# A change to a kernel

A Trainium2 kernel in Tile for eight cores. Each change is traced through the code before it is run; then its result is given, and at the end why.

## The inputs

From the reference program:

~~~python
kernel_name = 'mk_hybrid_d1_jaxref_r4_895a68'
~~~

The reference program's inputs, by name, type and shape, before any split over the cores:

~~~text
L0_attn_a_x: bfloat16 [2, 2048, 256]
L0_attn_a_wq: bfloat16 [256, 256]
L0_attn_a_wk: bfloat16 [256, 256]
L0_attn_a_wv: bfloat16 [256, 256]
L0_attn_a_wo: bfloat16 [256, 256]
L0_attn_b_Wqk: bfloat16 [256, 512]
L0_attn_b_bqk: bfloat16 [512]
L0_attn_b_Wgate: bfloat16 [256, 16]
L0_attn_b_bgate: bfloat16 [16]
L0_attn_b_Wproj: bfloat16 [256, 256]
L0_attn_b_bproj: bfloat16 [256]
L0_ffn_gate_w: bfloat16 [8, 256]
L0_ffn_w1: bfloat16 [8, 256, 256]
L0_ffn_w2: bfloat16 [8, 256, 256]
~~~

## The kernel

This version passes the check below. Parts that the changes do not touch are left out, as marked.

~~~python
import numpy as np
import ml_dtypes
from concourse import mybir
import concourse.bass as bass
from concourse.replica_groups import (
    CoreAddress,
    get_dma_mask_from_physical,
    logical_to_physical_core_id,
)
F32 = mybir.dt.float32
F16 = mybir.dt.float16
BF = mybir.dt.bfloat16
A = mybir.AluOpType
AF = mybir.ActivationFunctionType
AX = mybir.AxisListType
G8 = [list(range(8))]
NEG = -1e30
WIN = [256, 128, 64, 32, 16, 8]
# ... lines 19 to 26 stand in the diff
for _b in SBANK:
    _s = _o
    for _h in _b:
        SOFF[_h] = _o
        _o += SCOL[_h]
    SLEN.append((_s, _o - _s))
STOT = _o
PBLK = [(0, 2), (0, 1), (0, 0)] + [(h, d) for h in range(1, NH) for d in (1, 0)]
# ... lines 35 to 40 left out
STAGE = 4
# ... lines 42 to 104 left out
def kernel(tc, ins, outs):
    nc = tc.nc
    V, S, PE, GP = nc.vector, nc.scalar, nc.tensor, nc.gpsimd
# ... lines 108 to 123 left out
    with tc.sbuf_pool(name="const", bufs=1) as C, tc.sbuf_pool(name="mp", bufs=1) as MP, \
            tc.psum_pool(name="ps", bufs=1) as Q:
        NB = {"A": 4, "B": 2, "T": 2}
        def ps(tag, shape, dt=F32):
            return Q.tile(shape, dt, name=tag, bufs=NB[tag])
        xin = C.tile([128, 4, 256], BF, name="xin")
        xr = ins["L0_attn_a_x"].rearrange("o (t p) d -> p (o t) d", p=128)
# ... lines 131 to 135 left out
        nc.scalar.dma_start(out=wkv[:, :, 0:256], in_=ins["L0_attn_a_wk"].rearrange("(k p) n -> p k n", p=128))
        nc.sync.dma_start(out=wkv[:, :, 256:512], in_=ins["L0_attn_a_wv"].rearrange("(k p) n -> p k n", p=128))
        wq = C.tile([128, 2, 256], BF, name="wq")
        nc.sync.dma_start(out=wq[:], in_=ins["L0_attn_a_wq"].rearrange("(k p) n -> p k n", p=128))
# ... lines 140 to 144 left out
        nc.sync.dma_start(out=ew[:, 0], in_=ins["L0_ffn_w1"].rearrange("o (k p) n -> p (o k) n", p=128))
        nc.sync.dma_start(out=ew[:, 1], in_=ins["L0_ffn_w2"].rearrange("o (k p) n -> p (o k) n", p=128))
        wo = C.tile([128, 2, 256], BF, name="wo")
        nc.sync.dma_start(out=wo[:], in_=ins["L0_attn_a_wo"].rearrange("(k p) n -> p k n", p=128))
        gw = C.tile([8, 256], BF, name="gw")
        nc.sync.dma_start(out=gw[:], in_=ins["L0_ffn_gate_w"][:, :])
        wqk = C.tile([128, 2, 512], BF, name="wqk")
        nc.sync.dma_start(out=wqk[:], in_=ins["L0_attn_b_Wqk"].rearrange("(k p) n -> p k n", p=128))
        wg = C.tile([128, 2, 16], BF, name="wg")
        nc.sync.dma_start(out=wg[:], in_=ins["L0_attn_b_Wgate"].rearrange("(k p) n -> p k n", p=128))
        wp = C.tile([128, 2, 256], BF, name="wp")
        nc.sync.dma_start(out=wp[:], in_=ins["L0_attn_b_Wproj"].rearrange("(k p) n -> p k n", p=128))
        bqkT = C.tile([128, 4], BF, name="bqkT")
        nc.sync.dma_start(out=bqkT[:], in_=ins["L0_attn_b_bqk"].rearrange("(k p) -> p k", p=128))
        bk_bc = C.tile([128, 96], BF, name="bk_bc")
        nc.sync.dma_start(out=bk_bc[:], in_=ins["L0_attn_b_bqk"][256:352].partition_broadcast(128))
        bg_bc = C.tile([128, 16], BF, name="bg_bc")
# ... lines 162 to 174 stand in the diff
        for tab, til in ((cb, cbt), (cb2, cb2t), (cf, cft)):
            off = 0
            for k in tab:
                K[k] = til[:, off:off + tab[k].shape[1]]
                off += tab[k].shape[1]
        ident = K["ident"]
        expd = K["expd"].rearrange("p (a b) -> p a b", a=5)
        offm = pct[:, 16:32]
        mhalf = C.tile([128, 2], F32, name="mhalf")
        V.memset(mhalf[:], -0.5)
        jk = C.tile([128, 512], BF, name="jk")
        V.memset(jk[:], 0.0)
        wT = C.tile([128, 8, 2, 2, 256], BF, name="wT")
        gT = C.tile([128, 2, 8], BF, name="gT")
        allr = [C.tile([128, 8, 256], BF, name="allr%d" % t) for t in range(4)]
# ... lines 190 to 201 stand in the diff
        jmask = C.tile([128, JT], F16, name="jmask")
        def warm(n):
            junk = ps("A", [128, 512])
            for _ in range(n):
                PE.matmul(junk[:], lhsT=jk[:, 0:128], rhs=jk[:], start=True, stop=True, skip_group_check=True)
        def consts(k):
            if k == 0:
                for t in range(3):
                    GP.memset(allr[t][:].rearrange("p a b -> p (a b)"), 0.0)
            elif k == 1:
                GP.memset(allr[3][:].rearrange("p a b -> p (a b)"), 0.0)
# ... lines 213 to 224 stand in the diff
                GP.tensor_copy(mS0[:], K["maskS"])
                for h in range(NH):
                    c = SOFF[h]
                    GP.tensor_scalar(mS0[:, c:c + WIN[h] - 1], K["maskS"][:, c:c + WIN[h] - 1], pct[:, 8:9], None, op0=A.add)
                GP.tensor_copy(mS1[:, 127:SCOL[0]], K["maskS"][:, 127:SCOL[0]])
                GP.tensor_scalar(mS1[:, 0:127], K["maskS"][:, 0:127], pct[:, 8:9], None, op0=A.add)
        def evac(i, o, src):
            if i % 2 == 0:
                V.tensor_copy(o, src)
            else:
                S.activation(o, src, AF.Copy)
# ... lines 236 to 239 left out
        MS = {EN.PE, EN.DVE, EN.Activation, EN.Pool}
        class LN:
            def __init__(self, pool, src, order, xT, tag):
                self.P, self.src, self.order, self.xT, self.tag = pool, src, order, xT, tag
                self.mv, self.rs = {}, {}
            def pair(self, q):
                return self.order[2 * q:2 * q + 2]
# ... lines 247 to 251 left out
            def fin(self, q):
# ... lines 253 to 256 left out
                V.tensor_scalar(lv[:], mv[:, :, 1], 1e-5, None, op0=A.add)
                rs = self.P.tile([128, 2], F32, name="rs" + self.tag, bufs=2)
                self.rs[q] = rs
                return GP.tensor_tensor(rs[:], lv[:], mhalf[:], op=A.pow)
# ... lines 261 to 264 left out
            def norm(self, q):
                self.xnorm(q)
                self.xtr(q)
            def xnorm(self, q):
                self.xn = {}
                for i, t in enumerate(self.pair(q)):
                    xn = self.P.tile([128, 256], BF, name="xn" + self.tag, bufs=4)
                    V.tensor_scalar(xn[:], self.src[:, t], self.mv[q][:, i, 0:1], self.rs[q][:, i:i + 1],
                                    op0=A.subtract, op1=A.mult)
                    self.xn[i] = xn
            def xtr(self, q, e=(1, 0)):
                for i, t in enumerate(self.pair(q)):
                    pt = ps("T", [128, 2, 128], BF)
                    for d in range(2):
                        PE.transpose(pt[:, d], self.xn[i][:, d * 128:(d + 1) * 128], ident)
                    evac(e[i], self.xT[:, :, t * 128:(t + 1) * 128], pt[:])
        thr0 = K["thp"][:, 0:1]
        preo = K["thp"][:, 1:1 + ROUNDS]
        class Moe:
            def __init__(self, src, order):
                P = MP
                self.src, self.order = src, order
                self.xT = P.tile([128, 2, 512], BF, name="xTm")
                self.ln = LN(P, src, order, self.xT, "m")
                for n, sh, dt in (("lg", [128, 4, 8], F32), ("ex", [128, 4, 8], F32), ("gg", [128, 4, 8, 8], F32),
                                  ("rk", [128, 4, 8], F32), ("pr", [128, 4, 8], F32), ("sp", [128, 4, 8], F32),
                                  ("k0", [128, 4, 8], F32), ("uns", [128, 4, 8], F32), ("key", [128, 8, 4], F32)):
                    setattr(self, n, P.tile(sh, dt, name=n))
                self.keyt = self.key[:].rearrange("p e t -> p t e")
# ... lines 294 to 320 stand in the diff
                    for fh in range(2):
                        PE.matmul(py[:, t], lhsT=self.hT[:, e, fh, (hf * 2 + t) * 128:(hf * 2 + t + 1) * 128],
                                  rhs=wT[:, e, 1, fh], start=(fh == 0), stop=(fh == 1))
                self.ny += 1
                if self.ny in YD:
                    V.tensor_copy(self.y[:, e, hf * 2:hf * 2 + 2], py[:])
                else:
                    S.activation(self.y[:, e, hf * 2:hf * 2 + 2], py[:], AF.Copy)
            def logits(self, q):
                if self.pl is None:
                    self.pl = ps("B", [128, 4, 8])
                for t in self.ln.pair(q):
                    for d in range(2):
                        PE.matmul(self.pl[:, t], lhsT=self.xT[:, d, t * 128:(t + 1) * 128], rhs=gT[:, d], start=(d == 0), stop=(d == 1),
                                  skip_group_check=True)
            def gate(self):
                P = MP
                lg, ex, pr, gg = self.lg[:], self.ex[:], self.pr[:], self.gg[:]
                mx = P.tile([128, 4], F32, name="mx")
# ... lines 340 to 345 stand in the diff
                V.tensor_tensor(g4, g4, K["tie"].unsqueeze(1).to_broadcast([128, 4, 64]), op=A.is_gt)
                gf = gg.rearrange("p t e j -> p (t e) j")
                V.tensor_reduce(self.rk[:].rearrange("p t e -> p (t e)"), gf, axis=AX.X, op=A.add)
                sm = P.tile([128, 4], F32, name="sm")
                V.tensor_reduce(sm[:], ex, axis=AX.X, op=A.add)
                V.reciprocal(sm[:], sm[:])
                V.tensor_tensor(pr, ex, sm[:].unsqueeze(2).to_broadcast([128, 4, 8]), op=A.mult)
                V.tensor_tensor(gg, gg, pr.unsqueeze(2).to_broadcast([128, 4, 8, 8]), op=A.mult)
                V.scalar_tensor_tensor(self.k0[:], pr, -1.0, self.rk[:], op0=A.add, op1=A.subtract)
# ... lines 355 to 365 stand in the diff
                hT, y = self.hT, self.y
                self.gate()
                rv = P.tile([128, 8, 4], F32, name="rv")
                with tc.collective(replica_groups=G8, shared_outs=[rv[:]], sems=1) as cc:
                    inc = cc.remote_dma_broadcast_einops(rv[:], key[:], remote_sem=cc.sems[0],
                                                         rearrange="R p S t -> S p R t")
                    cc.wait_inc(cc.sems[0], inc, acquire=[rv[:]])
                if self is M1:
                    consts(3)
                self.go(NPRE)
                vals = ps("B", [128, 512])
                rvx = P.tile([128, 4, 8, JT], F32, name="rvx")
                for c4 in range(4):
                    V.tensor_copy(rvx[:, c4], rv[:, :, c4].unsqueeze(2).to_broadcast([128, 8, JT]))
                    PE.matmul(vals[:, c4 * 128:(c4 + 1) * 128], lhsT=rvx[:, c4].rearrange("p r j -> p (r j)"),
# ... lines 381 to 384 left out
                for r in range(ROUNDS):
                    cnt = P.tile([128, 1], F16, name="cnt", bufs=2)
                    V.tensor_scalar(msk[:], vals[:], thr if r == 0 else thr[:], 0.0, op0=A.is_ge, op1=A.add, accum_out=cnt[:])
                    pre = P.tile([128, 1], F32, name="pre", bufs=2)
                    V.tensor_tensor(pre[:], preo[:, r:r + 1], thr if r == 0 else thr[:], op=A.add)
                    self.go(3)
                    pc2 = ps("B", [128, JT])
                    PE.matmul(pc2[:], lhsT=cnt[:].to_broadcast([128, 128]), rhs=jmask[:], start=True, stop=True)
                    ge = P.tile([128, JT], F32, name="ge", bufs=2)
                    idx = P.tile([128, 1], F32, name="idx", bufs=2)
                    V.tensor_scalar(ge[:], pc2[:], CAP, 0.0, op0=A.is_ge, op1=A.add, accum_out=idx[:])
                    thr = P.tile([128, 1], F32, name="thr", bufs=2)
                    V.scalar_tensor_tensor(thr[:], idx[:], step, pre[:], op0=A.mult, op1=A.add)
                    step = step / (JT + 1)
                tsend = P.tile([128, 4], F32, name="tsend")
                V.tensor_copy(tsend[:], thr[:].to_broadcast([128, 4]))
                self.go(32)
                tall = P.tile([128, 8, 4], F32, name="tall")
                with tc.collective(replica_groups=G8, shared_outs=[tall[:]], sems=1) as cc:
                    inc = cc.remote_dma_broadcast_einops(tall[:], tsend[:], remote_sem=cc.sems[0],
                                                         repeat="R p t -> S p R t")
                    cc.wait_inc(cc.sems[0], inc, acquire=[tall[:]])
                dum = P.tile([128, 1], F32, name="dum")
                S.activation(dum[:], hT[:, 7, 1, 0:1], AF.Exp)
                scf = P.tile([128, 4, 8], F32, name="scf")
                sc = P.tile([128, 4, 8], BF, name="sc")
                V.tensor_tensor(scf[:], keyt, tall[:, :, 0].unsqueeze(1).to_broadcast([128, 4, 8]), op=A.is_ge)
                V.tensor_tensor(sc[:], scf[:], pr[:], op=A.mult)
                dgs = {}
                for i in (0, 1, 3, 2):
                    dg = P.tile([128, 128, 8], BF, name="dg%d" % i)
                    (GP if i == 3 else V).tensor_tensor(dg[:], id8[:], sc[:, tord[i]].unsqueeze(1).to_broadcast([128, 128, 8]), op=A.mult)
                    dgs[i] = dg
                for i, t in enumerate(tord):
                    pc = ps("B", [128, 256])
                    for e in range(8):
                        PE.matmul(pc[:], lhsT=dgs[i][:, :, e], rhs=y[:, e, t], start=(e == 0), stop=(e == 7))
                    done(i, t, pc)
        M1 = Moe(x1, (0, 1, 2, 3)) if STAGE >= 2 else None
        with tc.sbuf_pool(name="sa", bufs=1) as P:
            xT = P.tile([128, 2, 512], BF, name="xT")
# ... lines 426 to 437 left out
            bm2 = K["bmask"].unsqueeze(1).to_broadcast([128, 2, 136])
            caus4 = K["causal"].unsqueeze(1).to_broadcast([128, 4, 128])
            nc4 = K["ncaus"].unsqueeze(1).to_broadcast([128, 4, 128])
            pks, pqs, ams, ots, pos, ptos = {}, {}, {}, {}, {}, {}
            ln = LN(P, xin, (0, 1, 2, 3), xT, "a")
            def kvmm(t):
                pk = ps("A", [128, 512])
                for d in range(2):
                    PE.matmul(pk[:], lhsT=xT[:, d, t * 128:(t + 1) * 128], rhs=wkv[:, d], start=(d == 0), stop=(d == 1))
                pks[t] = pk
            kvr = {}
            def kv_act(t):
                src = pks[t][:, 0:256]
                r = P.tile([128, 256], F32, name="fr256", bufs=2)
                S.activation(r[:], src, AF.Relu, scale=-1.0)
                e = P.tile([128, 256], F32, name="fe256", bufs=2)
                S.activation(e[:], r[:], AF.Exp, scale=-1.0)
# ... lines 455 to 459 left out
            def kv_dve(t):
                if t != 1:
                    V.tensor_copy(vaug[:, t, :, 0:16], pks[t][:, 256:512].rearrange("p (h e) -> p h e", h=16))
                V.scalar_tensor_tensor(ktok[:, t], pks[t][:, 0:256], 1.0, kvr[t][:], op0=A.add, op1=A.max)
            def kvouter(dst, t, first, last):
                for hf in range(2):
                    PE.matmul(dst[:, hf], lhsT=ktok[:, t, hf * 128:(hf + 1) * 128],
                              rhs=vaug[:, t, hf * 8:(hf + 1) * 8].rearrange("p h e -> p (h e)"),
                              start=(first and hf == 0), stop=(last and hf == 1), skip_group_check=True)
            def qmm(hf):
                pq = ps("A", [128, 512])
                for d in range(2):
                    PE.matmul(pq[:], lhsT=wq[:, d, hf * 128:(hf + 1) * 128], rhs=xT[:, d], start=(d == 0), stop=(d == 1))
                pqs[hf] = pq
            qes = {}
            def qexp(hf):
                r = P.tile([128, 512], F32, name="fr512", bufs=2)
                S.activation(r[:], pqs[hf][:], AF.Relu, scale=-1.0)
                e = P.tile([128, 512], F32, name="fe512", bufs=2)
                S.activation(e[:], r[:], AF.Exp, scale=-1.0)
                qes[hf] = e
            def qfm(hf):
                V.scalar_tensor_tensor(qT[:, hf], pqs[hf][:], 1.0, qes[hf][:], op0=A.add, op1=A.max)
                qv = qT[:, hf].rearrange("p (c t) -> p c t", c=4)
                V.tensor_scalar(qp[:, hf, :, 0], qv, K["par"][:, 0:1], None, op0=A.mult)
                S.activation(qp[:, hf, :, 1], qv, AF.Copy, scale=K["par"][:, 1:2])
            def ktr():
                ptk = ps("T", [128, 2, 512], BF)
                for hf in range(2):
                    for t in range(4):
                        PE.transpose(ptk[:, hf, t * 128:(t + 1) * 128], ktok[:, t, hf * 128:(hf + 1) * 128], ident)
                for hf in range(2):
                    S.activation(kT[:, hf], ptk[:, hf], AF.Copy)
            cum = ps("B", [128, 2, 136])
            def cumstep(t):
                kvouter(cum, t, t == 0, t == 2)
                V.tensor_tensor(sx[:, t], cum[:], bm2, op=A.mult)
            def prefix():
                V.tensor_tensor(pw[:], allc[:].rearrange("p r f -> p f r"),
                                pct[:, 0:8].unsqueeze(1).to_broadcast([128, 34, 8]), op=A.mult)
                V.tensor_reduce(pref[:], pw[:], axis=AX.X, op=A.add)
                for hf in range(2):
                    V.tensor_tensor(px[:, hf], pref[:, hf * 17:(hf + 1) * 17].unsqueeze(1).to_broadcast([128, 8, 17]),
                                    K["bmask"].rearrange("p (h e) -> p h e", h=8), op=A.mult)
            def scores(c, dv):
                pas = {}
                for g in (1, 3, 2, 0):
                    pas[g] = ps("A", [128, 4, 128])
                    if g not in dv:
                        PE.matmul(pas[g][:], lhsT=ident, rhs=nc4, start=True, stop=False, skip_group_check=True)
                for g in (1, 0, 3, 2):
                    pA, dve = pas[g], g in dv
                    for hf in range(2):
                        PE.matmul(pA[:, 2 * hf:2 * hf + 2].rearrange("p a b -> p (a b)"),
# ... lines 514 to 517 left out
                    if dve:
                        V.tensor_tensor(a[:], pA[:], caus4, op=A.mult)
                    else:
                        S.activation(a[:], pA[:], AF.Relu)
                    ams[c, g] = a
            def numer(c):
                po = ps("B", [128, 272])
                for h in range(16):
                    hf, g, par = h // 8, (h % 8) // 2, h % 2
                    PE.matmul(po[:, h * 17:(h + 1) * 17], lhsT=ams[c, g][:, 2 * hf + par], rhs=vaug[:, c, h],
                              start=(h == 0), stop=False, skip_group_check=True)
                for hf in range(2):
                    o2 = po[:, hf * 136:(hf + 1) * 136]
                    qc = qT[:, hf, c * 128:(c + 1) * 128]
                    if c > 0:
                        PE.matmul(o2, lhsT=qc, rhs=sx[:, c - 1, hf], start=False, stop=False, skip_group_check=True)
                    PE.matmul(o2, lhsT=qc, rhs=px[:, hf].rearrange("p h e -> p (h e)"), start=False, stop=(hf == 1), skip_group_check=True)
                pos[c] = po
            def divide(c):
                po3 = pos[c][:].rearrange("p (h e) -> p h e", h=16)
                den = P.tile([128, 16], F32, name="den", bufs=2)
                V.tensor_scalar(den[:], po3[:, :, 16], 1e-6, None, op0=A.add)
                V.reciprocal(den[:], den[:])
                ot = P.tile([128, 16, 16], BF, name="ot", bufs=2)
                V.tensor_tensor(ot[:], po3[:, :, 0:16], den[:].unsqueeze(2).to_broadcast([128, 16, 16]), op=A.mult)
                ots[c] = ot
            def otr(c):
                otf = ots[c][:].rearrange("p h e -> p (h e)")
                pto = ps("T", [128, 2, 128], BF)
                for hf in range(2):
                    PE.transpose(pto[:, hf], otf[:, hf * 128:(hf + 1) * 128], ident)
# ... lines 549 to 556 stand in the diff
            def wprep(m):
                pt = ps("A", [128, 2, 256], BF)
                for k in range(2):
                    for d in range(2):
                        PE.transpose(pt[:, d, k * 128:(k + 1) * 128], ew[:, m, k, d * 128:(d + 1) * 128], ident)
                V.tensor_copy(mine[:, m], pt[:])
            with tc.manual_schedule(engines=MS):
                warm(11)
                ln.stats(0)
                ln.stats(1)
                consts(0)
                ln.norm(0)
                ln.xnorm(1)
                kvmm(0)
                kvmm(1)
                ln.xtr(1, (0, 0))
# ... lines 573 to 583 left out
                ptot = ps("B", [128, 2, 136])
                for t in range(4):
                    kvouter(ptot, t, t == 0, t == 3)
                    if t < 3:
                        warm(1)
                V.tensor_tensor(tot[:], ptot[:], bm2, op=A.mult)
                V.tensor_reduce(comp[:], tot[:].rearrange("p f (h e) -> p f e h", h=8), axis=AX.X, op=A.add)
                with tc.collective(replica_groups=G8, shared_outs=[allc[:]], sems=1) as cc:
                    inc = cc.remote_dma_broadcast_einops(allc[:], comp[:].rearrange("p a b -> p (a b)"),
                                                         remote_sem=cc.sems[0], repeat="R p f -> S p R f")
# ... lines 594 to 598 left out
                warm(5)
# ... lines 600 to 608 left out
                pg = ps("T", [128, 2, 8], BF)
                for d in range(2):
                    PE.transpose(pg[:, d, :], gw[:, d * 128:(d + 1) * 128], ident[0:8, 0:8])
                V.tensor_copy(gT[:], pg[:])
                with tc.collective(replica_groups=G8, shared_outs=[wT[:]], sems=1) as cc:
                    inc = cc.remote_dma_broadcast_einops(
                        wT[:].rearrange("p r a b c -> p r (a b c)"), mine[:].rearrange("p a b c -> p (a b c)"),
                        remote_sem=cc.sems[0], repeat="R p f -> S p R f")
# ... lines 617 to 624 left out
                owo(0)
                scores(3, (0, 2))
                otr(1)
                numer(2)
                divide(2)
                owo(1)
                if M1:
                    M1.ln.stats(0)
                otr(2)
                numer(3)
# ... lines 635 to 651 stand in the diff
            xT = P.tile([128, 2, 512], BF, name="xT")
            TO = (3, 2, 1, 0)
            lnb = LN(P, x2, TO, xT, "b")
        else:
            TO = (3, 2, 1, 0)
        def done1(i, t, pc):
            if STAGE >= 3 and i == 3:
                lnb.xnorm(0)
            V.tensor_tensor(x2[:, t], x1[:, t], pc[:], op=A.add)
# ... lines 661 to 664 left out
        if STAGE >= 2:
            with tc.manual_schedule(engines=MS):
                M1.run(TO, done1)
        M2 = None
        def attn_b():
            kd = P.tile([128, 512], BF, name="kd")
            q0 = P.tile([128, 512], BF, name="q0")
            qm = P.tile([128, NH, 512], BF, name="qm")
# ... lines 673 to 679 stand in the diff
            p4 = P.tile([128, 4, 4, 10], BF, name="p4")
            pT4 = P.tile([40, 512], BF, name="pT4")
            pr2 = P.tile([128, 5, 512], BF, name="pr2")
            pd = P.tile([128, 5, 512], BF, name="pd")
            gl = P.tile([128, 4, 16], F32, name="gl")
            gm = P.tile([128, 4], F32, name="gm")
            gt = P.tile([128, 4, 16], F32, name="gt")
            nmx = P.tile([128, 4, NH], F32, name="nmx")
            hka = halo[:, 256:460].rearrange("p (k h e) -> p k h e", k=2, h=NH)
            pSs, PTs, obs, oTs, pjs = {}, {}, {}, {}, {}
            def front(half):
                hs = slice(half * 256, half * 256 + 256)
                pk = ps("B", [128, 2, 256])
                for j, c in ((0, 256), (1, 0)):
                    for d in range(2):
                        PE.matmul(pk[:, j], lhsT=wqk[:, d, c:c + 128], rhs=xT[:, d, hs], start=(d == 0), stop=(d == 1))
                S.activation(kd[:, hs], pk[:, 0], AF.Identity, bias=bT[:, 2:3])
                V.tensor_scalar(q0[:, hs], pk[:, 1], bT[:, 0:1], None, op0=A.add)
            def qmask(half):
                hs = slice(half * 256, half * 256 + 256)
                for h in (0, 4, 1, 5, 2, 3):
                    m = K["hmq"][:, h:h + 1]
                    if h == 4:
                        GP.tensor_scalar(qm[:, h, hs], q0[:, hs], m, None, op0=A.mult)
                    elif h == 5:
                        S.activation(qm[:, h, hs], q0[:, hs], AF.Copy, scale=m)
                    else:
                        V.tensor_scalar(qm[:, h, hs], q0[:, hs], m, None, op0=A.mult)
            def back(half):
                hs = slice(half * 256, half * 256 + 256)
                pk = ps("T", [128, 2, 256])
                for j, c in ((0, 384), (1, 128)):
                    for d in range(2):
                        PE.matmul(pk[:, j], lhsT=wqk[:, d, c:c + 128], rhs=xT[:, d, hs], start=(d == 0), stop=(d == 1))
                S.activation(kc[:, 3 + half * 256:259 + half * 256], pk[:, 0], AF.Identity, bias=bT[:, 3:4])
                S.activation(qb[:, hs], pk[:, 1], AF.Identity, bias=bT[:, 1:2])
            def katok(half):
                pkt = ps("T", [128, 2, 96])
                for i in range(2):
                    t = half * 2 + i
                    for d in range(2):
# ... lines 721 to 737 stand in the diff
                    r.append((halo[:, 256 + c0:min(256, 256 + c1)], min(0, c1) - c0))
                if c1 > 0:
                    a0 = max(c0, 0)
                    r.append((kd[:, a0:c1], c1 - a0))
                return r
            def s_mm(t):
                pss = []
                for b, hs in enumerate(SBANK):
                    o0, ln_ = SLEN[b]
                    pS = ps("A", [128, 512])
                    mk = mS0[:, o0:o0 + ln_] if t == 0 else mS1[:] if (t == 1 and b == 0) else K["maskS"][:, o0:o0 + ln_]
                    PE.matmul(pS[:, 0:ln_], lhsT=ident, rhs=mk, start=True, stop=False, skip_group_check=True)
                    for h in hs:
                        c = SOFF[h] - o0
                        for ap, n in kslice(t * 128 - (WIN[h] - 1), t * 128 + 128):
                            PE.matmul(pS[:, c:c + n], lhsT=qm[:, h, t * 128:(t + 1) * 128], rhs=ap,
                                      start=False, stop=(h == hs[-1]), skip_group_check=True)
                            c += n
                    pss.append(pS)
                pSs[t] = pss
# ... lines 758 to 762 left out
            def sexp(t):
                Pb = Pbs[t % 2]
                for b, hs in enumerate(SBANK):
                    for h in hs:
                        c = SOFF[h] - SLEN[b][0]
                        e0 = PEND[h]
                        S.activation(Pb[:, e0 - SCOL[h]:e0], pSs[t][b][:, c:c + SCOL[h]], AF.Exp, bias=nmx[:, t, h:h + 1])
            def ptr(t, ee):
                Pb = Pbs[t % 2]
                PT = P.tile([128, 13, 128], BF, name="PT", bufs=2)
                for b0, n in ((0, 8), (8, 5)):
                    pp = ps("T", [128, 8, 128], BF)
                    for i in range(n):
                        PE.transpose(pp[:, i], Pb[:, (b0 + i) * 128:(b0 + i + 1) * 128], ident)
                    evac(ee[0 if b0 == 0 else 1], PT[:, b0:b0 + n], pp[:, 0:n])
                PTs[t] = PT
            def av(t):
                pav = ps("B" if t > 1 else "A", [128, NH, 17])
                for i, (h, dl) in enumerate(PBLK):
                    kb = t - dl
                    rk = hka[:, kb + 2, h] if kb < 0 else ka[:, kb, h]
                    PE.matmul(pav[:, h], lhsT=PTs[t][:, i], rhs=rk, start=(i == 0), stop=(i == 12), skip_group_check=True)
                dn = P.tile([128, NH], F32, name="dn", bufs=2)
                V.reciprocal(dn[:], pav[:, :, 16])
                V.tensor_tensor(dn[:], dn[:], gt[:, t, 0:NH], op=A.mult)
                ob = P.tile([128, NH, 16], BF, name="ob", bufs=2)
                V.tensor_tensor(ob[:], pav[:, :, 0:16], dn[:].unsqueeze(2).to_broadcast([128, NH, 16]), op=A.mult)
                obs[t] = ob
            def avt(t):
                pot = ps("T", [96, 128], BF)
                PE.transpose(pot[:], obs[t][:].rearrange("p h e -> p (h e)"), ident)
                oT = P.tile([96, 128], BF, name="oTb", bufs=4)
                S.activation(oT[:], pot[:], AF.Copy)
                oTs[t] = oT
            def pj_early(ts):
                pj = ps("B", [128, 2, 256])
                for k, t in enumerate(ts):
                    for i in range(5):
                        PE.matmul(pj[:, k], lhsT=pr2[:, i, t * 128:(t + 1) * 128], rhs=wp[:, 1] if i < 4 else wpX[:],
                                  start=(k == 0 and i == 0), stop=False, skip_group_check=True)
                    pjs[t] = pj[:, k]
            def pj_late(t):
                PE.matmul(pjs[t], lhsT=oTs[t][:], rhs=wp[0:96, 0], start=False, stop=True, skip_group_check=True)
                V.tensor_tensor(x3[:, t], xbp[:, t], pjs[t], op=A.add)
            def gates_mm():
                pgt = ps("B", [128, 4, 16])
                for t in range(4):
                    for d in range(2):
                        PE.matmul(pgt[:, t], lhsT=xT[:, d, t * 128:(t + 1) * 128], rhs=wg[:, d], start=(d == 0), stop=(d == 1))
                V.tensor_tensor(gl[:], pgt[:], bg_bc[:].unsqueeze(1).to_broadcast([128, 4, 16]), op=A.add)
                V.tensor_reduce(gm[:], gl[:], axis=AX.X, op=A.max)
                V.tensor_tensor(gl[:], gl[:], gm[:].unsqueeze(2).to_broadcast([128, 4, 16]), op=A.subtract)
                S.activation(gl[:], gl[:], AF.Exp)
            def gates2():
                V.tensor_reduce(gm[:], gl[:], axis=AX.X, op=A.add)
                V.reciprocal(gm[:], gm[:])
                V.tensor_tensor(gt[:], gl[:], gm[:].unsqueeze(2).to_broadcast([128, 4, 16]), op=A.mult)
# ... lines 820 to 829 stand in the diff
                pS4s.append(pS4)
                first = True
                for t in range(4):
                    for o in range(5):
                        if o < 4:
                            dst = pS4[:, t, o, 2:10]
                        else:
                            dst = pS4[:, t, :, 0:2]
                        PE.matmul(dst, lhsT=pd[:, o, t * 128:(t + 1) * 128], rhs=K["blk8"],
                                  start=first, stop=True, skip_group_check=True)
                        first = False
            def w4_soft1():
                V.tensor_tensor(s4[:].rearrange("p t o h -> p (t o) h"), pS4s[0][:].rearrange("p t o h -> p (t o) h"),
                                offm.unsqueeze(2).to_broadcast([128, 16, 10]), op=A.add)
                V.tensor_reduce(m4[:], s4[:].rearrange("p t o h -> p t h o"), axis=AX.X, op=A.max)
                V.tensor_tensor(s4[:], s4[:], m4[:].unsqueeze(2).to_broadcast([128, 4, 4, 10]), op=A.subtract)
                S.activation(s4[:], s4[:], AF.Exp, scale=0.25)
            def w4_soft2():
                V.tensor_reduce(m4[:], s4[:].rearrange("p t o h -> p t h o"), axis=AX.X, op=A.add)
                V.reciprocal(m4[:], m4[:])
                V.tensor_tensor(m4[:], m4[:], gt[:, :, 6:16], op=A.mult)
                V.tensor_tensor(p4[:], s4[:], m4[:].unsqueeze(2).to_broadcast([128, 4, 4, 10]), op=A.mult)
            def w4_tr():
                pp4 = ps("B", [40, 4, 128], BF)
                for t in range(4):
                    PE.transpose(pp4[:, t], p4[:, t].rearrange("p o h -> p (o h)"), ident)
                V.tensor_copy(pT4[:], pp4[:].rearrange("p t c -> p (t c)"))
            def w4_exp(i):
# ... lines 858 to 864 stand in the diff
                    S.activation(pes[:], pe[:], AF.Copy)
                    GP.tensor_tensor(pr2[:, i], pes[:], kk, op=A.mult)
            def halo_send():
# ... lines 868 to 874 stand in the diff
                        cc.remote_dma(halo[:], send[:], remote_sem=cc.sems[0], **_route(arm, (r + 1) % 8))
                        cc.wait_inc(cc.sems[0], _count(arm, (r - 1) % 8, r), acquire=[halo[:]])
# ... lines 877 to 906 stand in the diff
                    GP.tensor_tensor(xbp[:, t], x2[:, t], bp_bc[:], op=A.add)
# ... lines 908 to 917 stand in the diff
                w4_soft2()
                sexp(0)
                av(2)
                w4_tr()
                ptr(1, (1, 0))
                w4_exp(0)
                w4_exp(1)
                avt(2)
                av(1)
# ... lines 927 to 929 left out
                ptr(0, (1, 0))
# ... lines 931 to 933 left out
                pj_late(2)
                if M2:
                    M2.ln.stats(0)
                av(0)
                pj_early((1, 0))
                avt(0)
                pj_late(1)
# ... lines 941 to 953 stand in the diff
            attn_b()
            SB.__exit__(None, None, None)
        res = C.tile([128, 4, 256], BF, name="res")
        def fin(i, t, pc):
            V.tensor_tensor(res[:, t], x3[:, t], pc[:], op=A.add)
        outv = out.rearrange("b (r t p) d -> t p (b r) d", r=4, p=128)
        def ship():
# ... lines 961 to 973 left out
        if STAGE >= 4:
            with tc.manual_schedule(engines=MS):
                M2.run(TO, fin)
        else:
            for t in range(4):
                V.tensor_copy(res[:, t], [None, x1, x2, x3][STAGE][:, t])
                if STAGE == 1:
                    GP.memset(allr[t][:].rearrange("p a b -> p (a b)"), 0.0)
        ship()
~~~

## The check

Each version is built for the chip and then run in the instruction-level simulator with its race detector on. The run must end, and the outputs must be finite and agree with the reference within bounds. A version can fail by a data race, a semaphore race, a deadlock, NaN or inf, wrong values, a read of memory that it has not written, or a refusal by the build. The simulator fills memory that was never written with NaN and refuses most reads of bytes that still belong to an earlier tile. Tile gives a tile its slot at its first write; tiles of one tag take their slots in the order in which the code first writes them, while other ready work may be reordered; a deadlock over slots is found when the kernel is built.

## Change 1, to the kernel above

~~~diff
--- before.py
+++ after.py
@@ -19,8 +19,8 @@
 NH = 6
 SCOL = [w + 127 for w in WIN]
 SBANK = [[0], [1, 5], [2, 3, 4]]
-NPRE = 8
-YD = (1, 2)
+NPRE = 6
+YD = (1, 3, 5, 7, 9, 11, 13)
 SOFF = {}
 SLEN = []
 _o = 0
@@ -162,13 +162,9 @@
         nc.sync.dma_start(out=bg_bc[:], in_=ins["L0_attn_b_bgate"][:].partition_broadcast(128))
         bp_bc = C.tile([128, 256], BF, name="bp_bc")
         nc.sync.dma_start(out=bp_bc[:], in_=ins["L0_attn_b_bproj"][:].partition_broadcast(128))
-        bqv = ins["L0_attn_b_bqk"].rearrange("(k p) -> p k", p=256)
-        bXb = C.tile([128, 2], BF, name="bXb")
         wpX = C.tile([128, 256], BF, name="wpX")
         for o in range(4):
-            nc.sync.dma_start(out=bXb[32 * o:32 * o + 32], in_=bqv[96:128])
             nc.sync.dma_start(out=wpX[32 * o:32 * o + 32], in_=ins["L0_attn_b_Wproj"][96:128, :])
-        bX = C.tile([128, 2], F32, name="bX")
         cb2t = C.tile([128, cb2_arr.shape[1]], BF, name="cb2t")
         nc.sync.dma_start(out=cb2t[:], in_=cb2_d[:, :])
         K = {}
@@ -190,12 +186,11 @@
         vaug = C.tile([128, 4, 16, 17], BF, name="vaug")
         GP.memset(vaug[:], 1.0)
         ka = C.tile([128, 4, NH, 17], BF, name="ka")
-        send = C.tile([128, 468], BF, name="send")
+        send = C.tile([128, 464], BF, name="send")
         Pbs = [C.tile([128, 1664], BF, name="Pb%d" % i) for i in range(2)]
         mS0 = C.tile([128, STOT], BF, name="mS0")
         mS1 = C.tile([128, SCOL[0]], BF, name="mS1")
-        wX = C.tile([128, 2, 2, 128], BF, name="wX")
-        halo = C.tile([128, 468], BF, name="halo")
+        halo = C.tile([128, 464], BF, name="halo")
         xbp = C.tile([128, 4, 256], F32, name="xbp")
         bT = C.tile([128, 5], F32, name="bT")
         id8 = C.tile([128, 128, 8], BF, name="id8")
@@ -213,12 +208,7 @@
                 GP.tensor_copy(id8[:], ident.unsqueeze(2).to_broadcast([128, 128, 8]))
                 GP.memset(ka[:], 1.0)
                 GP.tensor_copy(jmask[:], K["jmask"])
-                GP.tensor_copy(bX[:], bXb[:])
                 GP.tensor_copy(bT[:, 0:4], bqkT[:])
-                for j in range(2):
-                    for d in range(2):
-                        GP.tensor_copy(wX[:, d, j].rearrange("p (a b) -> p a b", a=4),
-                                       wqk[:, d, j * 256 + 96:j * 256 + 128].unsqueeze(1).to_broadcast([128, 4, 32]))
             else:
                 for pb in Pbs:
                     GP.memset(pb[:], 0.0)
@@ -294,27 +284,32 @@
                 self.pl = None
                 self.hT = P.tile([128, 8, 2, 512], BF, name="hT")
                 self.y = P.tile([128, 8, 4, 256], BF, name="y")
-                units = []
-                for hf in (order[0] // 2, order[2] // 2):
-                    u = [(self.l1, 0), (self.l1, 1)]
-                    for e in range(8):
-                        u.append((self.l2, e))
-                        if e + 2 < 8:
-                            u.append((self.l1, e + 2))
-                    units += [(f, e, hf) for f, e in u]
-                self.units = units
+                ha, hb = order[0] // 2, order[2] // 2
+                self.ha = ha
+                a1 = [(self.l1, e, ha) for e in (6, 7)]
+                a2 = [(self.l2, e, ha) for e in range(8)]
+                b1 = [(self.l1, e, hb) for e in range(8)]
+                b2 = [(self.l2, e, hb) for e in range(8)]
+                self.units = [a2[0], a2[1], a1[0], a2[2], a1[1], a2[3], b1[0], a2[4], b1[1], a2[5], b1[2], a2[6], b1[3], a2[7],
+                              b1[4], b2[0], b1[5], b2[1], b1[6], b2[2], b1[7], b2[3], b2[4], b2[5], b2[6], b2[7]]
                 self.ny = 0
+                self.phs = {}
             def go(self, n):
                 for f, e, hf in self.units[:n]:
                     f(e, hf)
                 self.units = self.units[n:]
-            def l1(self, e, hf):
-                ph = ps("A", [128, 2, 256])
+            def l1mm(self, e, hf, tag):
+                ph = ps(tag, [128, 2, 256])
                 for fh in range(2):
                     for d in range(2):
                         PE.matmul(ph[:, fh], lhsT=wT[:, e, 0, d, fh * 128:(fh + 1) * 128], rhs=self.xT[:, d, hf * 256:(hf + 1) * 256],
                                   start=(d == 0), stop=(d == 1))
-                S.activation(self.hT[:, e, :, hf * 256:(hf + 1) * 256], ph[:], AF.Gelu)
+                self.phs[e] = ph
+            def l1act(self, e, hf):
+                S.activation(self.hT[:, e, :, hf * 256:(hf + 1) * 256], self.phs[e][:], AF.Gelu)
+            def l1(self, e, hf):
+                self.l1mm(e, hf, "A")
+                self.l1act(e, hf)
             def l2(self, e, hf):
                 py = ps("A", [128, 2, 256])
                 for t in range(2):
@@ -340,6 +335,8 @@
                 V.tensor_reduce(mx[:], self.pl[:], axis=AX.X, op=A.max)
                 V.tensor_tensor(lg, self.pl[:], mx[:].unsqueeze(2).to_broadcast([128, 4, 8]), op=A.subtract)
                 S.activation(ex, lg, AF.Exp)
+                for e in range(6):
+                    self.l1act(e, self.ha)
                 V.tensor_tensor(gg, lg.unsqueeze(2).to_broadcast([128, 4, 8, 8]),
                                 lg.unsqueeze(3).to_broadcast([128, 4, 8, 8]), op=A.subtract)
                 g4 = gg.rearrange("p t e j -> p t (e j)")
@@ -355,11 +352,14 @@
                 V.tensor_reduce(self.sp[:].rearrange("p t e -> p (t e)"), gf, axis=AX.X, op=A.add)
                 V.tensor_scalar(self.uns[:], self.sp[:], 0.9, -100.0, op0=A.is_ge, op1=A.mult)
                 V.tensor_tensor(self.keyt, self.k0[:], self.uns[:], op=A.add)
-            def half(self, n):
+            def half(self):
                 self.ln.xnorm(1)
-                self.go(n)
-                self.ln.xtr(1, (1, 0))
+                for e in range(4):
+                    self.l1mm(e, self.ha, "A")
+                self.ln.xtr(1, (0, 0))
                 self.logits(1)
+                for e in range(4, 6):
+                    self.l1mm(e, self.ha, "T")
             def run(self, tord, done):
                 P = MP
                 xT, key, keyt, pr = self.xT, self.key, self.keyt, self.pr
@@ -549,8 +549,8 @@
                 oT = P.tile([128, 2, 128], BF, name="oT", bufs=2)
                 S.activation(oT[:], pto[:], AF.Copy)
                 ptos[c] = oT
-            def owo(c):
-                pw2 = ps("T", [128, 256])
+            def owo(c, tag="T"):
+                pw2 = ps(tag, [128, 256])
                 for hf in range(2):
                     PE.matmul(pw2[:], lhsT=ptos[c][:, hf], rhs=wo[:, hf], start=(hf == 0), stop=(hf == 1))
                 V.tensor_tensor(x1[:, c], xin[:, c], pw2[:], op=A.add)
@@ -635,17 +635,21 @@
                 divide(3)
                 owo(2)
                 if M1:
+                    warm(4)
                     M1.ln.bn(1, 0)
                 otr(3)
                 if M1:
                     M1.ln.xnorm(0)
-                owo(3)
+                    warm(2)
+                owo(3, "A")
                 if M1:
-                    M1.ln.xtr(0)
                     M1.ln.bn(1, 1)
                     M1.ln.fin(1)
+                    warm(1)
+                    M1.ln.xtr(0)
                     M1.logits(0)
-                    M1.half(4)
+                    warm(1)
+                    M1.half()
         if STAGE >= 3:
             SB = tc.sbuf_pool(name="sb", bufs=1)
             P = SB.__enter__()
@@ -673,7 +677,6 @@
             kc = P.tile([128, 515], BF, name="kc")
             qb = P.tile([128, 512], BF, name="qb")
             qx = P.tile([128, 512], BF, name="qx")
-            kxr = P.tile([128, 512], BF, name="kxr")
             k4 = P.tile([128, 515], BF, name="k4")
             s4 = P.tile([128, 4, 4, 10], F32, name="s4")
             m4 = P.tile([128, 4, 10], F32, name="m4")
@@ -721,17 +724,10 @@
                         PE.matmul(pkt[:, i], lhsT=xT[:, d, t * 128:(t + 1) * 128], rhs=wqk[:, d, 256:352], start=(d == 0), stop=(d == 1))
                 V.tensor_tensor(ka[:, half * 2:half * 2 + 2, :, 0:16], pkt[:].rearrange("p t (h e) -> p t h e", h=NH),
                                 bk_bc[:].rearrange("p (h e) -> p h e", h=NH).unsqueeze(1).to_broadcast([128, 2, NH, 16]), op=A.add)
-            def xproj(j):
-                px_ = ps("B", [128, 512])
-                for d in range(2):
-                    PE.matmul(px_[:], lhsT=wX[:, d, j], rhs=xT[:, d], start=(d == 0), stop=(d == 1))
-                if j == 1:
-                    S.activation(kxr[:], px_[:], AF.Identity, bias=bX[:, 1:2])
-                else:
-                    V.tensor_scalar(qx[:], px_[:], bX[:, 0:1], None, op0=A.add)
             def shifts():
                 for o in range(4):
-                    GP.tensor_copy(k4[32 * o:32 * o + 32, o:512], kxr[32 * o:32 * o + 32, 0:512 - o])
+                    V.tensor_copy(k4[32 * o:32 * o + 32, o:512], kd[96:128, 0:512 - o])
+                    V.tensor_copy(qx[32 * o:32 * o + 32, :], q0[96:128, :])
             def kslice(c0, c1):
                 r = []
                 if c0 < 0:
@@ -820,10 +816,10 @@
             def halo_in():
                 V.tensor_copy(kc[:, 0:3], halo[:, 461:464])
                 for o in range(1, 4):
-                    V.tensor_copy(k4[32 * o:32 * o + 32, 0:o], halo[32 * o:32 * o + 32, 468 - o:468])
+                    V.tensor_copy(k4[32 * o:32 * o + 32, 0:o], halo[96:128, 256 - o:256])
             def w4_prod(o):
                 a, b = (qb[:], kc[:, 3 - o:515 - o]) if o < 4 else (qx[:], k4[:, 0:512])
-                (GP if o in (0, 1) else V).tensor_tensor(pd[:, o], a, b, op=A.mult)
+                (GP if o == 0 else V).tensor_tensor(pd[:, o], a, b, op=A.mult)
             pS4s = []
             def w4_score():
                 pS4 = ps("B", [128, 4, 4, 10])
@@ -858,7 +854,7 @@
                 pe = ps("A", [128, 512])
                 PE.matmul(pe[:], lhsT=expd[0:40, i], rhs=pT4[:], start=True, stop=True)
                 kk = kc[:, 3 - i:515 - i] if i < 4 else k4[:, 0:512]
-                if i % 2 == 0:
+                if i != 0:
                     V.tensor_tensor(pr2[:, i], pe[:], kk, op=A.mult)
                 else:
                     pes = P.tile([128, 512], BF, name="pes", bufs=2)
@@ -868,7 +864,6 @@
                 GP.tensor_copy(send[:, 0:256], kd[:, 256:512])
                 GP.tensor_copy(send[:, 256:460], ka[:, 2:4].rearrange("p a b c -> p (a b c)"))
                 GP.tensor_copy(send[:, 460:464], kc[:, 511:515])
-                GP.tensor_copy(send[:, 464:468], kxr[:, 508:512])
                 with tc.collective(replica_groups=G8, shared_outs=[halo[:]], sems=1, alternate_barrier_sems=True) as cc:
                     for arm in tc.SwitchCoreId([EN.Pool], n=128):
                         r = arm.logical % 8
@@ -877,30 +872,28 @@
             with tc.manual_schedule(engines=MS):
                 lnb.xtr(0)
                 front(1)
+                back(1)
+                katok(1)
+                halo_send()
                 lnb.xnorm(1)
                 qmask(1)
                 warm(2)
                 lnb.xtr(1)
                 front(0)
-                katok(1)
                 s_mm(3)
                 smax(3)
-                back(1)
                 sexp(3)
-                xproj(1)
-                halo_send()
-                qmask(0)
-                s_mm(2)
                 back(0)
                 katok(0)
-                xproj(0)
+                gates_mm()
+                s_mm(2)
                 smax(2)
                 sexp(2)
-                gates_mm()
+                qmask(0)
+                gates2()
+                ptr(3, (1, 1))
+                halo_in()
                 shifts()
-                ptr(3, (1, 1))
-                gates2()
-                halo_in()
                 for o in (0, 1, 2, 3, 4):
                     w4_prod(o)
                 for t in TO:
@@ -908,10 +901,10 @@
                 s_mm(1)
                 smax(1)
                 sexp(1)
+                av(3)
+                ptr(2, (1, 0))
                 w4_score()
-                av(3)
                 w4_soft1()
-                ptr(2, (0, 1))
                 avt(3)
                 s_mm(0)
                 smax(0)
@@ -941,13 +934,15 @@
                 if M2:
                     M2.ln.bn(1, 0)
                     M2.ln.xnorm(0)
+                    warm(2)
                 pj_late(0)
                 if M2:
-                    M2.ln.xtr(0)
                     M2.ln.bn(1, 1)
                     M2.ln.fin(1)
+                    M2.ln.xtr(0)
                     M2.logits(0)
-                    M2.half(4)
+                    warm(1)
+                    M2.half()
         if STAGE >= 3:
             if STAGE >= 4:
                 M2 = Moe(x3, TO)
~~~

### Trace

1. The hunks in order.
   - NPRE goes 8 to 6, and `YD` lengthens.
   - bqv, bXb and bX are dropped.
   - `send` and `halo` shrink from 468 to 464 columns, and wX goes with its Pool copies.
   - Moe gets a new 26-unit list, `phs`, and `l1mm`/`l1act`.
   - `gate` gains six `l1act` calls.
   - `half()` holds four "A" and two "T" tiles.
   - `owo` takes a tag. The M1 tail gains warms and moves `xtr(0)`.
   - kxr and xproj go. `shifts` fills k4 and qx from kd and q0 on the Vector engine.
   - `halo_in` takes k4's head from `halo[96:128, 256-o:256]`.
   - `w4_prod` and `w4_exp` change engines.
   - halo_send loses one copy. attn_b is reordered. The M2 tail matches the M1 tail.

2. Moe unit list. Is each hT block written before it is read, and does every unit run? The counts are a1 2, a2 8, b1 8, b2 8, so 26. Listed: a2[0], a2[1], l1(6), a2[2], l1(7), a2[3], b1[0], a2[4], b1[1], a2[5], b1[2], a2[6], b1[3], a2[7], then b1[4], b2[0], b1[5], b2[1], b1[6], b2[2], b1[7], b2[3] to b2[7]; that is 26. a2[6] follows l1(6), a2[7] follows l1(7), b2[0] follows b1[0], and b2[7] follows b1[7]. Blocks 0 to 5 of `ha` come from the gate's `l1act`, traced before `self.go(NPRE)`. `go(6)`, then 3 per round, then `go(32)` exhausts the list before the final y matmuls.

3. `half()`. Do the xT columns exist? M1's order is (0,1,2,3), so ha = 0 and columns 0:256, tiles 0 and 1, written by `M1.ln.xtr(0)` ahead of `half()`. M2's TO is (3,2,1,0), so ha = 1 and columns 256:512, tiles 3 and 2, again pair 0. `xnorm(1)` resets `self.xn = {}`, and both tails call `xtr(0)` first, so pair 0 is not lost.

4. PSUM slots. NB gives A 4, B 2, T 2, eight banks in all. In `half`, e = 0 to 3 take all four A slots. The two `xtr(1,(0,0))` tiles take T and are evacuated by `V.tensor_copy`. Then e = 4 and 5 take T after those copies. Can anything needing an A or T slot stand before the releases? `run` shows `self.gate()` as its first emitting call. `gate` allocates no PSUM; it reads `self.pl`, whose matmuls precede l1mm 4 and 5 on TensorE. Vector makes lg, ScalarE runs Exp and then six Gelus, which release 4 A and 2 T. The first l2 is the fifth A request and waits for Gelu 0. ScalarE's Exp waits on Vector's lg only, and Vector's lg on logits only. The chain has no cycle.

5. Earlier A owners: in the M1 tail, `warm` junk tiles and `owo(3,"A")`, whose reader `V.tensor_tensor(x1[:, c]...)` precedes `bn(1,1)`. In the M2 tail: pe, av(1), av(0), junk, each with a reader already queued. `pl` needs a B slot. The pj_early tile for (1,0) ends at `pj_late(0)`, before `logits(0)`, and the other at `pj_late(2)`. Junk tiles are written but not read, so no uninitialised read arises; jk is memset.

6. Vector y copies under YD. ny runs 1 to 16, with odd values to 13 on Vector. Could Vector block on something behind itself? A y copy waits for py, which waits for hT from ScalarE and an A slot freed by an earlier y copy or Gelu. All are traced earlier, and `pc2` comes after the units on TensorE. No loop.

7. Replacement of wX and bX. Old kxr used wqk columns 1*256+96 = 352:384 with bias bqk[352:384]. kd is `wqk[:, d, 256:384]` with `bT[:, 2:3]` = bqk[256+p]; rows 96:128 are therefore columns 352:384 with the same bias. Old qx used columns 96:128 with bias 96:128; q0 rows 96:128 carry columns 96:128 and `bT[:, 0:1]`. kd and q0 are BF, as was kxr. Values agree.

8. `shifts`. o = 0 writes k4[0:32, 0:512] from kd[96:128, 0:512]; o = 2 writes k4[64:96, 2:512] from kd[96:128, 0:510]; o = 3 writes k4[96:128, 3:512]. qx gets all four blocks, 0:512. Sources are complete: `front(1)` and `front(0)` both stand before it. Is a copy from quadrant 3 into quadrant o legal? Each has one input of 32 partitions starting at 96 and an output at 32o. The Trainium skill's VectorE page tracks input and output start quadrants separately when deciding what is held, and its hang needs two SBUF inputs in different quadrants; a one-input copy is not that. The shift stays on quadrant boundaries.

9. `halo_in`. Old source was kxr columns 512-o..511 from the neighbour. Now `halo[96:128, 256-o:256]` comes from `send[:, 0:256]` = kd[:, 256:512], so kd columns 512-o..511. For o = 1, column 255 is kd 511; for o = 3, 253:256 is kd 509..511. Heads 0:o and tails o:512 cover `k4[:, 0:512]`.

10. Earlier `halo_send`. It reads kd[:, 256:512] (front(1)), ka[:, 2:4] (katok(1)) and kc[:, 511:515] (back(1) writes 259:515). All three calls precede it. All four pieces of send, 256 + 204 + 4 = 464 columns, are filled. Does the Pool wait inside the arm hang? It needs only the neighbours' sends, which depend on work before this point; Pool's h = 4 mask comes later and is merely delayed. The order of collectives is unchanged, so barrier semaphores alternate as before.

11. Reordered attention. s_mm(3) reads kd from 384-255 = 129, after front(0); s_mm(2) from 1; s_mm(1) needs qm half 0, and qmask(0) precedes it. s_mm(3) takes 3 A slots, and s_mm(2)'s second tile waits for sexp(3), already queued. Pbs[1]: sexp(3), ptr(3), sexp(1). Pbs[0]: sexp(2), ptr(2), sexp(0). The order holds. av(3) reads PT(3), ka 1 to 3 (katok(0) done) and gt (gates2 done).

12. B tiles: front, front, pgt, av(3), pS4, av(2), pp4. av(3)'s readers precede pS4's soft1; av(2) waits for av(3), and pp4 for pS4. T in the opening: two xtr, back, katok, two xtr, each with a queued reader. No cycle.

13. w4_prod for o = 1 on Vector reads SBUF only. w4_exp i = 1 and 3 on Vector reads one PSUM input, pe, with kk from SBUF; i = 0 goes through ScalarE to pes, so Pool does not touch PSUM.

14. Weighing. The riskiest new accesses are the six PSUM tiles held across `half` to `gate`, closed by the six `self.l1act(e, self.ha)` before any new A or T request, and the cross-quadrant copies, closed by column arithmetic. Residual risk lies in unseen lines naming a removed tile. The forecast is a pass.

Verdict before the run: it passes the check (chance of passing: 80 in 100).

### Result

The version passed the check.

## Why change 1 passed

A near version read memory that it had not written, or went out of bounds:

~~~text
concourse.bass_interp.WorkerFailure: Worker process crashed during simulation: 1 (exit code 1), 2 (exit code 1), 3 (exit code 1), 5 (exit code 1), 6 (exit code 1), 7 (exit code 1), 8 (exit code 1)
Worker 1 raised RuntimeError: Attempt to read data for sbuf tensor send_160 (id: 34) accessed memory that's partially uninitialized
(The other workers' errors are in this exception's `raised`, and on stderr.)
~~~

From that version to this one:

~~~diff
--- before.py
+++ after.py
@@ -187,9 +187,9 @@
         GP.memset(vaug[:], 1.0)
         ka = C.tile([128, 4, NH, 17], BF, name="ka")
-        send = C.tile([128, 468], BF, name="send")
+        send = C.tile([128, 464], BF, name="send")
         Pbs = [C.tile([128, 1664], BF, name="Pb%d" % i) for i in range(2)]
         mS0 = C.tile([128, STOT], BF, name="mS0")
         mS1 = C.tile([128, SCOL[0]], BF, name="mS1")
-        halo = C.tile([128, 468], BF, name="halo")
+        halo = C.tile([128, 464], BF, name="halo")
         xbp = C.tile([128, 4, 256], F32, name="xbp")
         bT = C.tile([128, 5], F32, name="bT")
~~~

The easiest place to break was the size of `send` after `GP.tensor_copy(send[:, 464:468], kxr[:, 508:512])` was removed. `cc.remote_dma(halo[:], send[:], ...)` reads the whole tile, so every column needs a writer.

Three Pool copies remain. They fill 0:256 from `kd`, 256:460 from `ka` (2·6·17 = 204 columns) and 460:464 from `kc`. With `C.tile([128, 464], BF, name="send")` they cover the tile exactly.

The near version kept 468 columns in both tiles. Nothing there wrote columns 464 to 467, and its message says a read of `send_160` was "partially uninitialized". The message names the tensor but not the reading instruction; in the printed code the only reader of `send` is the remote DMA.

The rule comes from the message and the check: the remote DMA's read may not touch bytes that were never written.

On the receiving side nothing needs the lost columns. `halo_in` takes the `k4` heads from `halo[96:128, 256 - o:256]`, which is the neighbour's `kd` columns 512-o to 511, and `kc` from 461:464. The sources are ready because `front(1)`, `back(1)` and `katok(1)` precede `halo_send()`.

On a chip. No chip run of this version is shown, and a pass in the simulator leaves that open.

The trace in hindsight. The forecast was right. Step 10 decided it: "All four pieces of send, 256 + 204 + 4 = 464 columns, are filled". Its sum is right, but it lists three pieces, not four. Step 10 is also false in taking `cc.wait_inc` itself to hold the Pool inside the arm: by default `cc.wait_inc` executes nothing and holds no engine; later reads and writes of `halo` wait. Step 14 ranks the PSUM tiles and the quadrant copies as riskiest and leaves out the send width, which the near version's run shows was the fragile line. Step 5 is false where it counts junk among the tiles "each with a reader already queued": as its own last sentence says, a junk tile has no reader, so only its matmuls hold the slot. Step 5 also rests partly on left-out lines around `av(1)`. The pass settles the slot-cycle doubts of steps 4 to 6 and 12, and the builder's acceptance of the copies in step 8.

To carry over. When a change removes one of the copies that fill a buffer sent whole by a remote DMA, add up the remaining copies' columns against the sent tile's declared width, and check that no reader of the received tile still uses the dropped columns.
